# A change to a kernel

A Trainium2 kernel in raw Bass. Each change is traced through the code before it is run; then its result is given, and at the end why.

## The inputs

From the reference program:

~~~python
kernel_name = 'mk_rec_standalone_d1_rec_r8_0aeb01'
~~~

The reference program's inputs, by name, type and shape:

~~~text
r_group: int32 [512, 48]
L0_rec_person_embed: float32 [12501, 256]
L0_rec_first_embed: float32 [12500, 1]
L0_rec_p: float32 [256]
L0_rec_W1: float32 [256, 30]
L0_rec_b1: float32 [30]
L0_rec_W2: float32 [30, 1]
L0_rec_b2: float32 [1]
~~~

## The kernel

This version passes the check below.

~~~python
import concourse.bass as bass
from concourse import mybir
from contextlib import ExitStack
def group_scores_program(nc, r_group, table, p, w1, b1, w2, b2, sum_rows, gate_rows, out):
    F32, I32 = mybir.dt.float32, mybir.dt.int32
    ALU, ACT, AX = mybir.AluOpType, mybir.ActivationFunctionType, mybir.AxisListType
    P = 128
    B, G = r_group.shape
    PERSONS, WIDTH = table.shape
    D = WIDTH - 2
    FIRSTS = PERSONS - 1
    HID = w1.shape[1]
    CH = D // P
    PAIRS = G * (G - 1) // 2
    XH = 3
    HEADS = 2
    LEAD = XH + HEADS
    RN = G - LEAD
    ROWS = (RN - 1) // 2
    HALF = RN // 2 if RN % 2 == 0 else 0
    HALF_AT = ROWS * RN
    HEADS_AT = HALF_AT + HALF
    X_AT = HEADS_AT + sum(G - 1 - XH - a for a in range(HEADS))
    RING = G + ROWS
    QB = 4
    CT = P // QB
    U = CH * QB
    SEGS = 3
    SEG = PAIRS // SEGS
    OB = 2 * QB
    GT = OB * G // P
    STEP_QUADS = 4
    STEP_B = STEP_QUADS * QB
    STEPS = B // STEP_B
    HALF_TILE = P // 2
    TILE_ROWS = B * G // P
    SOON = 2 * GT
    SMALL = 2.0 ** -60
    ROWS_FIRST = -(-SEG // RN)
    ROWS_DVE = (14, 14, 14, 15)
    ROWS_DVE_LAST = (13, 13, 13, 13)
    GATE_STRIDE = CT // QB
    PQ = 2
    GATE_ROWS = max(SEGS, STEP_QUADS)
    QUARTER = SEG // QB
    TAIL = SEGS * CT
    EARLY_STEP = STEPS - 5
    FG = B // P
    LATE = P - STEP_B
    LAST_ORDER = (0, 2, 1)
    OCTS_BLOCK = P // OB
    IH = TILE_ROWS // 2
    assert D == CH * P and PAIRS == SEGS * SEG and SEG <= 512 and GT * P == OB * G and 2 * QB * G == 3 * P and 1 + HID <= CT
    assert STEPS * STEP_B == B and TILE_ROWS == STEPS * 2 * GT and X_AT + sum(G - 1 - a for a in range(XH)) == PAIRS
    assert GATE_ROWS <= GATE_STRIDE and STEP_QUADS == 2 * PQ and 2 * SEG <= X_AT and SEG + QUARTER <= 512
    assert ROWS_FIRST < min(ROWS_DVE + ROWS_DVE_LAST) and max(ROWS_DVE + ROWS_DVE_LAST) < ROWS
    with ExitStack() as ctx:
        def sb(name, shape, dt=F32):
            return ctx.enter_context(nc.sbuf_tensor(name, shape, dt))
        def psum(name, shape):
            return ctx.enter_context(nc.psum_tensor(name, shape, F32))
        def sem(name):
            return ctx.enter_context(nc.semaphore(name))
        ident = sb("ident", [P, P])
        spread = sb("spread", [P, P])
        weights = sb("weights", [P, CH, CT])
        bias1 = sb("bias1", [P, 1])
        w2_col = sb("w2_col", [P, 1])
        gate_w = sb("gate_w", [P, GATE_ROWS, CT])
        bias2 = sb("bias2", [P, 1])
        w2_all = sb("w2_all", [P, HID])
        w2_sum = sb("w2_sum", [P, 1])
        raw_soon = sb("raw_soon", [P, SOON], I32)
        soon = sb("soon", [P, SOON])
        soon_neg = sb("soon_neg", [P, SOON])
        soon_idx = sb("soon_idx", [P, SOON], I32)
        raw_rows = sb("raw_rows", [IH, 2, P], I32)
        rows_in = sb("rows_in", [IH, 2, P])
        rows_neg = sb("rows_neg", [IH, 2, P])
        rows_of_persons = sb("rows_of_persons", [IH, 2, P])
        person_idx = sb("person_idx", [P, TILE_ROWS], I32)
        from_end = sb("from_end", [P, TILE_ROWS], I32)
        firsts_table = sb("firsts_table", [P, TILE_ROWS, 2])
        firsts = sb("firsts", [P, TILE_ROWS])
        group_of = sb("group_of", [P, GT, P])
        oct_of = sb("oct_of", [P, OCTS_BLOCK])
        firsts_octs = sb("firsts_octs", [P, FG, OCTS_BLOCK])
        gathered = sb("gathered", [P, 2, GT, D + 2])
        ringed = sb("ringed", [P, STEP_QUADS, U, RING])
        pairs = sb("pairs", [P, 2, CH, QB, X_AT])
        scaled_w = sb("scaled_w", [P, 2, CH, QB, XH, CT])
        hidden = sb("hidden", [P, STEP_QUADS, PAIRS])
        gates = sb("gates", [P, 2, PQ, QUARTER])
        all_sums = sb("all_sums", [P, FG, PAIRS])
        all_gates = sb("all_gates", [P, FG, PAIRS])
        last_gates = sb("last_gates", [TAIL, SEG])
        last_sums = sb("last_sums", [TAIL, SEG])
        stat = sb("stat", [P, 5, FG])
        DEN, NUM, RDEN, FIRST, TOTAL = range(5)
        last_stat = sb("last_stat", [TAIL, 2])
        last_rden = sb("last_rden", [P, 1])
        result = sb("result", [FG, P])
        members = psum("members", [P, 2, 512])
        score = psum("score", [P, 2, SEGS, 512])
        gates_of = score[:, 0, 0:PQ, SEG:SEG + QUARTER]
        last_gates_of = members[0:TAIL, 0, P:P + SEG]
        last_ratio = members[:, 1, 3 * P:3 * P + 2]
        s_soon, s_rows, s_const, s_w2 = sem("s_soon"), sem("s_rows"), sem("s_const"), sem("s_w2")
        s_zero, s_ident0, s_ident = sem("s_zero"), sem("s_ident0"), sem("s_ident")
        s_scaled = sem("s_scaled")
        s_soon_idx, s_rows_ready, s_rowsT, s_idx = sem("s_soon_idx"), sem("s_rows_ready"), sem("s_rowsT"), sem("s_idx")
        s_gath_even = [sem("s_gath_even0"), sem("s_gath_even1")]
        s_gath_odd = [sem("s_gath_odd0"), sem("s_gath_odd1")]
        s_tabled = sem("s_tabled")
        s_firsts, s_by_oct = sem("s_firsts"), sem("s_by_oct")
        s_masks = sem("s_masks")
        s_members = sem("s_members")
        s_ringed = sem("s_ringed")
        s_first_seg = sem("s_first_seg")
        s_edve = sem("s_edve")
        s_eact = sem("s_eact")
        s_epool = sem("s_epool")
        s_score = sem("s_score")
        s_read = sem("s_read")
        s_sumout = [sem(f"s_sumout{q}") for q in range(STEP_QUADS)]
        s_gateout = [sem(f"s_gateout{h}") for h in range(2)]
        s_last_score = sem("s_last_score")
        s_last_hidden = sem("s_last_hidden")
        s_last_made = sem("s_last_made")
        s_last_tanh = sem("s_last_tanh")
        s_stat, s_last_stat, s_ratio = sem("s_stat"), sem("s_last_stat"), sem("s_ratio")
        s_early, s_late = sem("s_early"), sem("s_late")
        s_last_sums = sem("s_last_sums")
        s_exp, s_total, s_totalT, s_res, s_chain, s_out = (sem("s_exp"), sem("s_total"), sem("s_totalT"), sem("s_res"),
                                                           sem("s_chain"), sem("s_out"))
        def ring_from(q, k0, nk):
            a = ringed[:, q, 0:1, LEAD + k0:LEAD + 1 + k0]
            return bass.AP(a.tensor, a.offset, [a.ap[0], [RING, U], [1, nk], [1, RN]])
        def repeated(ring, nk):
            return bass.AP(ring.tensor, ring.offset, [ring.ap[0], ring.ap[1], [0, nk], [1, RN]])
        def rows_of(slot, k0, nk):
            return pairs[:, slot, :, :, (k0 - 1) * RN:(k0 - 1 + nk) * RN].rearrange("p c b (k i) -> p (c b) k i", i=RN)
        def steps(eng, body):
            body(0)
            with eng.Fori(1, STEPS - 1) as n:
                body(n)
            body(STEPS - 1)
        def is_first(n):
            return isinstance(n, int) and n == 0
        def is_last(n):
            return isinstance(n, int) and n == STEPS - 1
        def quads_to(n, q):
            return STEP_QUADS * n + q + 1
        def rows_dve(n, q):
            return (ROWS_DVE_LAST if is_last(n) else ROWS_DVE)[q]
        def is_last_quad(n, q):
            return is_last(n) and q == STEP_QUADS - 1
        def half_before(n, q):
            if q == 0 and not is_first(n):
                return n - 1, 1
            if q == PQ and not is_last(n):
                return n, 0
            return None
        def beyond(n, q):
            return is_last(n) and q >= STEP_QUADS
        with nc.Block() as block:
            @block.sync
            def _(sp):
                flat = r_group.rearrange("b i -> (b i)")
                sp.dma_start(raw_soon[:, :], flat[0:SOON * P].rearrange("(j r) -> r j", r=P),
                             allow_slow_non_contiguous=True).then_inc(s_soon, 16)
                sp.dma_start(raw_rows[:, :, :], flat.rearrange("(h n r) -> n h r", h=2, r=P)).then_inc(s_rows, 16)
                sp.wait_ge(s_zero, 1)
                sp.dma_start(weights[:, :, 1:1 + HID], w1.rearrange("(c p) h -> p c h", p=P)).then_inc(s_const, 16)
                sp.dma_start(weights[:, :, 0:1], p.rearrange("(c p a) -> p c a", p=P, a=1),
                             allow_slow_non_contiguous=True).then_inc(s_const, 16)
                for t in range(QB):
                    sp.dma_start(bias1[CT * t + 1:CT * t + 1 + HID, :], b1.rearrange("(h a) -> h a", a=1)).then_inc(s_const, 16)
                    sp.dma_start(w2_col[CT * t + 1:CT * t + 1 + HID, :], w2).then_inc(s_const, 16)
                sp.dma_start(bias2[:, :], b2.rearrange("(a n) -> a n", a=1).broadcast_to([P, 1])).then_inc(s_const, 16)
                sp.dma_start(w2_all[:, :], w2.rearrange("h a -> a h").broadcast_to([P, HID])).then_inc(s_const, 16)
                def fetch_early(steps_done, done, pieces):
                    for s in s_gateout:
                        sp.wait_ge(s, 16 * PQ * SEGS * steps_done)
                    for s in s_sumout:
                        sp.wait_ge(s, 16 * steps_done)
                    for place, rows in pieces:
                        sp.dma_start(place, rows).then_inc(done, 16)
                whole = P * (FG - 1)
                def store_gates(n, h):
                    for qq in range(PQ):
                        quad_rows = gate_rows[bass.ds(STEP_B * n + QB * (PQ * h + qq), QB), :]
                        for s in range(SEGS):
                            part = quad_rows[:, s * SEG:(s + 1) * SEG].rearrange("t (j w) -> j t w", w=QUARTER)
                            sp.dma_start(part, gates[s:P:GATE_STRIDE, h, qq, :]).then_inc(s_gateout[h], 16)
                def step(n):
                    for q in range(STEP_QUADS):
                        if is_last(n) and q == 1:
                            fetch_early(STEPS - 1, s_late, [(dst[0:LATE, FG - 1, :], rows[whole:whole + LATE, :])
                                                            for dst, rows in ((all_gates, gate_rows), (all_sums, sum_rows))])
                        if is_last_quad(n, q):
                            for i, s in enumerate(LAST_ORDER):
                                sp.wait_ge(s_last_hidden, i + 1)
                                sp.dma_start(last_sums[CT * s + q:CT * (s + 1):GATE_STRIDE, :],
                                             hidden[0:P:CT, q, s * SEG:(s + 1) * SEG]).then_inc(s_last_sums, 16)
                            continue
                        sp.wait_ge(s_read, quads_to(n, q))
                        if is_last(n):
                            for s in range(SEGS):
                                sp.dma_start(last_sums[CT * s + q:CT * (s + 1):GATE_STRIDE, :],
                                             hidden[0:P:CT, q, s * SEG:(s + 1) * SEG]).then_inc(s_last_sums, 16)
                        else:
                            sp.dma_start(sum_rows[bass.ds(STEP_B * n + QB * q, QB), :],
                                         hidden[0:P:CT, q, :]).then_inc(s_sumout[q], 16)
                        if half_before(n, q):
                            store_gates(*half_before(n, q))
                step(0)
                with sp.Fori(1, EARLY_STEP) as n:
                    step(n)
                fetch_early(STEPS - P // STEP_B, s_early,
                            [(dst[:, 0:FG - 1, :], rows[0:whole, :].rearrange("(g p) w -> p g w", p=P))
                             for dst, rows in ((all_gates, gate_rows), (all_sums, sum_rows))])
                with sp.Fori(EARLY_STEP, STEPS - 1) as n:
                    step(n)
                step(STEPS - 1)
                sp.wait_ge(s_res, 1)
                sp.dma_start(out.rearrange("(g p) -> g p", p=P), result[:, :]).then_inc(s_out, 16)
                sp.wait_ge(s_out, 16)
            @block.gpsimd
            def _(pool):
                def gather(o, tiles, done):
                    for j in tiles:
                        tile = GT * o + j
                        idx = (soon_idx if tile < SOON else person_idx)[:, tile:tile + 1]
                        nc.gpsimd.indirect_dma_start(
                            gathered[:, o % 2, j, :], None, table[:, :],
                            bass.IndirectOffsetOnAxis(ap=idx, axis=0)).then_inc(done[o % 2], 16)
                def gather_even(o):
                    gather(o, range(GT - 1), s_gath_even)
                def gather_odd(o):
                    gather(o, (GT - 1,), s_gath_odd)
                def multiply(n, q):
                    quad = STEP_QUADS * n + q
                    pool.wait_ge(s_ringed, quad + 1)
                    if quad >= 2:
                        pool.wait_ge(s_score, quad - 1)
                    k0 = rows_dve(n, q) + 1
                    nc.gpsimd.tensor_tensor(rows_of(q % 2, k0, ROWS + 1 - k0),
                                            repeated(ringed[:, q, :, LEAD:G], ROWS + 1 - k0),
                                            ring_from(q, k0, ROWS + 1 - k0), ALU.mult).then_inc(s_epool, 1)
                nc.gpsimd.memset(ident[:, :], 0.0).then_inc(s_ident0, 1)
                pool.wait_ge(s_ident0, 1)
                nc.gpsimd.affine_select(out=ident[:, :], in_=ident[:, :], compare_op=ALU.not_equal, fill=1.0,
                                        base=0, pattern=[[-1, P]], channel_multiplier=1).then_inc(s_ident, 1)
                pool.wait_ge(s_soon_idx, 1)
                for o in range(2):
                    gather_even(o)
                    gather_odd(o)
                for n in range(STEPS):
                    for q in range(STEP_QUADS):
                        multiply(n, q)
                        o = 2 * n + (q + 1) // 2 + 1
                        if n == 0 and q == 1:
                            pool.wait_ge(s_idx, 1)
                        if 2 <= o < 2 * STEPS:
                            (gather_even if q % 2 else gather_odd)(o)
                nc.gpsimd.memset(group_of[:, :, :], 1.0)
                nc.gpsimd.memset(oct_of[:, :], 1.0)
                nc.gpsimd.memset(spread[:, :], 0.0).then_inc(s_ident0, 1)
                pool.wait_ge(s_ident0, 2)
                groups8 = group_of[:, :, :].rearrange("p j (o g) -> p j o g", g=OB)
                nc.gpsimd.affine_select(out=groups8, in_=groups8, compare_op=ALU.is_ge, fill=0.0, base=0,
                                        pattern=[[P, GT], [0, OCTS_BLOCK], [-G, OB]], channel_multiplier=1)
                nc.gpsimd.affine_select(out=oct_of[:, :], in_=oct_of[:, :], compare_op=ALU.is_ge, fill=0.0, base=0,
                                        pattern=[[-OB, OCTS_BLOCK]], channel_multiplier=1).then_inc(s_ident0, 1)
                pool.wait_ge(s_ident0, 3)
                nc.gpsimd.affine_select(out=groups8, in_=groups8, compare_op=ALU.is_ge, fill=0.0, base=G - 1,
                                        pattern=[[-P, GT], [0, OCTS_BLOCK], [G, OB]], channel_multiplier=-1)
                nc.gpsimd.affine_select(out=oct_of[:, :], in_=oct_of[:, :], compare_op=ALU.is_ge, fill=0.0, base=OB - 1,
                                        pattern=[[OB, OCTS_BLOCK]], channel_multiplier=-1).then_inc(s_masks, 1)
                last_of = spread[:, LATE:P].rearrange("p (q t) -> p q t", t=QB)
                for s in range(SEGS):
                    nc.gpsimd.affine_select(out=last_of, in_=last_of, compare_op=ALU.not_equal, fill=1.0, base=-CT * s,
                                            pattern=[[-1, STEP_QUADS], [-GATE_STRIDE, QB]],
                                            channel_multiplier=1).then_inc(s_ident0, 1)
                    pool.wait_ge(s_ident0, 4 + s)
            @block.vector
            def _(dve):
                chain = [0]
                def link(ins):
                    chain[0] += 1
                    ins.then_inc(s_chain, 1)
                    dve.wait_ge(s_chain, chain[0])
                def person_rows(idx, rows, neg, raw):
                    nc.vector.tensor_scalar(neg, raw, 0.0, None, ALU.is_lt)
                    link(nc.vector.tensor_scalar(rows, raw, float(PERSONS - 1), float(-PERSONS), ALU.min, ALU.max))
                    return nc.vector.scalar_tensor_tensor(out=idx, in0=neg, scalar=float(PERSONS), in1=rows,
                                                          op0=ALU.mult, op1=ALU.add)
                nc.vector.memset(bias1[:, :], 0.0)
                nc.vector.memset(gate_w[:, :, :], 0.0)
                nc.vector.memset(w2_col[:, :], 0.0)
                nc.vector.memset(weights[:, :, :], 0.0).then_inc(s_zero, 1)
                dve.wait_ge(s_soon, 16)
                person_rows(soon_idx[:, :], soon[:, :], soon_neg[:, :], raw_soon[:, :]).then_inc(s_soon_idx, 1)
                dve.wait_ge(s_rows, 16)
                link(nc.vector.tensor_copy(rows_in[:, :, :], raw_rows[:, :, :]))
                person_rows(rows_of_persons[:, :, :], rows_of_persons[:, :, :], rows_neg[:, :, :],
                            rows_in[:, :, :]).then_inc(s_rows_ready, 1)
                nc.vector.memset(last_sums[:, :], 0.0)
                nc.vector.memset(stat[:, NUM, :], 0.0)
                nc.vector.memset(stat[:, DEN, :], 0.0)
                dve.wait_ge(s_rowsT, 1)
                nc.vector.tensor_copy(person_idx[:, :], members[:, 1, 0:TILE_ROWS])
                nc.vector.tensor_copy(from_end[:, :], members[:, 1, TILE_ROWS:2 * TILE_ROWS]).then_inc(s_idx, 1)
                dve.wait_ge(s_const, 16 * (2 * QB + 4))
                link(nc.vector.tensor_reduce(out=w2_sum[:, :], in_=w2_all[:, :], axis=AX.X, op=ALU.add))
                link(nc.vector.tensor_scalar(w2_sum[:, :], w2_sum[:, :], 0.25, None, ALU.mult))
                nc.vector.scalar_tensor_tensor(out=bias2[:, :], in0=bias2[:, :], scalar=0.5, in1=w2_sum[:, :],
                                               op0=ALU.mult, op1=ALU.add)
                nc.vector.tensor_scalar(weights[:, :, 0:1], weights[:, :, 0:1], SMALL, None, ALU.mult)
                nc.vector.tensor_scalar(weights[:, :, 1:1 + HID], weights[:, :, 1:1 + HID], 0.5, None, ALU.mult)
                for t in range(QB):
                    own = gate_w[CT * t:CT * (t + 1), 0:1, GATE_STRIDE * t:GATE_STRIDE * t + 1]
                    own = bass.AP(own.tensor, own.offset, [own.ap[0], [CT + 1, GATE_ROWS]])
                    one = w2_col[CT * t:CT * (t + 1), :]
                    one = bass.AP(one.tensor, one.offset, [one.ap[0], [0, GATE_ROWS]])
                    nc.vector.tensor_scalar(own, one, 0.25, None, ALU.mult)
                nc.vector.tensor_scalar(bias1[:, :], bias1[:, :], 0.5, None, ALU.mult).then_inc(s_scaled, 1)
                def step(n):
                    for q in range(STEP_QUADS):
                        dve.wait_ge(s_ringed, quads_to(n, q))
                        if not (is_first(n) and q < 2):
                            dve.wait_ge(s_score, quads_to(n, q - 2))
                        here = members[:, q % 2, 0:U * G].rearrange("p (u i) -> p u i", i=G)
                        for c in range(CH):
                            head = here[:, c * QB:(c + 1) * QB, 0:XH]
                            nc.vector.tensor_tensor(
                                scaled_w[:, q % 2, c, :, :, :],
                                bass.AP(head.tensor, head.offset, list(head.ap) + [[0, CT]]),
                                bass.AP(weights[:, c, :].tensor, weights[:, c, :].offset,
                                        [weights[:, c, :].ap[0], [0, QB], [0, XH], [1, CT]]), ALU.mult)
                        for k0, nk, done in ((1, ROWS_FIRST, s_first_seg),
                                             (1 + ROWS_FIRST, rows_dve(n, q) - ROWS_FIRST, s_edve)):
                            nc.vector.tensor_tensor(rows_of(q % 2, k0, nk), repeated(here[:, :, LEAD:G], nk),
                                                    ring_from(q, k0, nk), ALU.mult).then_inc(done, 1)
                dve.wait_ge(s_scaled, 1)
                steps(dve, step)
                dve.wait_ge(s_tabled, 2 * STEPS)
                link(nc.vector.tensor_copy(firsts[:, :], firsts_table[:, :, 0]))
                nc.vector.copy_predicated(firsts[:, :], from_end[:, :], firsts_table[:, :, 1]).then_inc(s_firsts, 1)
                def pooled(g, num, sums, weight):
                    dve.wait_ge(s_exp, g + 1)
                    link(nc.vector.tensor_tensor_reduce(out=sums, in0=sums, in1=weight, scale=1.0, scalar=0.0,
                                                        op0=ALU.mult, op1=ALU.add, accum_out=num))
                for g in range(FG - 1):
                    pooled(g, stat[:, NUM, g:g + 1], all_sums[:, g, :], all_gates[:, g, :])
                pooled(FG - 1, stat[0:LATE, NUM, FG - 1:FG], all_sums[0:LATE, FG - 1, :], all_gates[0:LATE, FG - 1, :])
                dve.wait_ge(s_masks, 1)
                dve.wait_ge(s_by_oct, 1)
                octs = members[:, 1, 0:FG * OCTS_BLOCK].rearrange("p (g o) -> p g o", g=FG)
                mask = oct_of[:, :]
                mask = bass.AP(mask.tensor, mask.offset, [mask.ap[0], [0, FG], mask.ap[1]])
                nc.vector.tensor_tensor(firsts_octs[:, :, :], octs, mask, ALU.mult).then_inc(s_stat, 1)
                dve.wait_ge(s_stat, 1)
                link(nc.vector.tensor_reduce(out=stat[:, FIRST, :], in_=firsts_octs[:, :, :], axis=AX.X, op=ALU.add))
                link(nc.vector.tensor_scalar(stat[:, FIRST, :], stat[:, FIRST, :], SMALL, None, ALU.mult))
                link(nc.vector.reciprocal(stat[:, RDEN, 0:FG - 1], stat[:, DEN, 0:FG - 1]))
                link(nc.vector.tensor_tensor(stat[:, TOTAL, 0:FG - 1], stat[:, NUM, 0:FG - 1], stat[:, RDEN, 0:FG - 1], ALU.mult))
                link(nc.vector.tensor_tensor(stat[:, TOTAL, 0:FG - 1], stat[:, TOTAL, 0:FG - 1], stat[:, FIRST, 0:FG - 1], ALU.add))
                dve.wait_ge(s_last_sums, 16 * SEGS * STEP_QUADS)
                dve.wait_ge(s_exp, FG + 1)
                nc.vector.tensor_tensor_reduce(out=last_sums[:, :], in0=last_sums[:, :], in1=last_gates[:, :], scale=1.0,
                                               scalar=0.0, op0=ALU.mult, op1=ALU.add,
                                               accum_out=last_stat[:, 1:2]).then_inc(s_last_stat, 1)
                dve.wait_ge(s_ratio, 1)
                link(nc.vector.reciprocal(last_rden[:, :], last_ratio[:, 0:1]))
                nc.vector.scalar_tensor_tensor(out=stat[:, TOTAL, FG - 1:FG], in0=last_ratio[:, 1:2], scalar=last_rden[:, :],
                                               in1=stat[:, FIRST, FG - 1:FG], op0=ALU.mult, op1=ALU.add).then_inc(s_total, 1)
            @block.tensor
            def _(pe):
                pe.wait_ge(s_ident, 1)
                def transpose_quad(q, octs):
                    slot = q // 2
                    if q % 2 == 0:
                        pe.wait_ge(s_gath_even[slot], 16 * (GT - 1) * octs)
                        parts = ((0, 0, P, 0), (1, 0, HALF_TILE, P))
                    else:
                        pe.wait_ge(s_gath_odd[slot], 16 * octs)
                        parts = ((2, 0, P, HALF_TILE), (1, HALF_TILE, P, 0))
                    for c in range(CH):
                        for j, p0, p1, col in parts:
                            last = nc.tensor.transpose(members[:, q % 2, c * QB * G + col:c * QB * G + col + p1 - p0],
                                                       gathered[p0:p1, slot, j, c * P:(c + 1) * P], ident[p0:p1, p0:p1])
                    last.then_inc(s_members, 1)
                pe.wait_ge(s_rows_ready, 1)
                for k, rows in enumerate((rows_of_persons, rows_neg)):
                    for h in range(2):
                        last = nc.tensor.transpose(members[:, 1, (2 * k + h) * IH:(2 * k + h + 1) * IH], rows[:, h, :],
                                                   ident[0:IH, 0:IH])
                last.then_inc(s_rowsT, 1)
                transpose_quad(0, 1)
                pe.wait_ge(s_idx, 1)
                transpose_quad(1, 1)
                pe.wait_ge(s_scaled, 1)
                def make_gates(h):
                    for qq in range(PQ):
                        for s in range(SEGS):
                            for j in range(QB):
                                at = s * SEG + j * QUARTER
                                nc.tensor.matmul(gates_of[CT * j:CT * (j + 1), qq, :], gate_w[:, s, :],
                                                 hidden[:, PQ * h + qq, at:at + QUARTER],
                                                 start=(s == 0), stop=(s == SEGS - 1))
                def make_last_gates(q, s):
                    return nc.tensor.matmul(last_gates_of[CT * s:CT * (s + 1), :], gate_w[:, q, :],
                                            hidden[:, q, s * SEG:(s + 1) * SEG], start=(q == 0), stop=(q == STEP_QUADS - 1))
                def make_scores(q, s):
                    width = min(SEG, X_AT - s * SEG)
                    for c in range(CH):
                        for t in range(QB):
                            last = nc.tensor.matmul(score[CT * t:CT * (t + 1), q % 2, s, 0:width], weights[:, c, :],
                                                    pairs[:, q % 2, c, t, s * SEG:s * SEG + width],
                                                    start=(c == 0), stop=(c == CH - 1))
                    return last
                def make_head_scores(q):
                    col = X_AT - (SEGS - 1) * SEG
                    for a in range(XH):
                        for c in range(CH):
                            for t in range(QB):
                                nc.tensor.matmul(score[CT * t:CT * (t + 1), q % 2, SEGS - 1, col:col + G - 1 - a],
                                                 scaled_w[:, q % 2, c, t, a, :], ringed[:, q, c * QB + t, a + 1:G],
                                                 start=(c == 0), stop=(c == CH - 1))
                        col += G - 1 - a
                def step(n):
                    for q in range(STEP_QUADS):
                        if not (is_first(n) and q < 2):
                            pe.wait_ge(s_read, quads_to(n, q - 2))
                        pe.wait_ge(s_first_seg, quads_to(n, q))
                        first = make_scores(q, 0)
                        make_head_scores(q)
                        if is_last_quad(n, q):
                            first.then_inc(s_last_score, 1)
                            for earlier in range(q):
                                pe.wait_ge(s_read, quads_to(n, earlier))
                                for s in range(SEGS):
                                    make_last_gates(earlier, s)
                            pe.wait_ge(s_epool, quads_to(n, q))
                            pe.wait_ge(s_eact, quads_to(n, q))
                            make_scores(q, 2).then_inc(s_last_score, 1)
                            pe.wait_ge(s_edve, quads_to(n, q))
                            make_scores(q, 1).then_inc(s_last_score, 1)
                            continue
                        if half_before(n, q):
                            pe.wait_ge(s_read, quads_to(n, q - 1))
                            make_gates(half_before(n, q)[1])
                        pe.wait_ge(s_edve, quads_to(n, q))
                        if not beyond(n, q + 2):
                            transpose_quad((q + 2) % STEP_QUADS, n + 1 if q < 2 else n + 2)
                        pe.wait_ge(s_epool, quads_to(n, q))
                        make_scores(q, 1)
                        pe.wait_ge(s_eact, quads_to(n, q))
                        make_scores(q, 2).then_inc(s_score, 1)
                steps(pe, step)
                pe.wait_ge(s_firsts, 1)
                pe.wait_ge(s_masks, 1)
                for j in range(GT):
                    last = nc.tensor.matmul(members[:, 1, 0:2 * STEPS], group_of[:, j, :], firsts[:, j:TILE_ROWS:GT],
                                            start=(j == 0), stop=(j == GT - 1))
                last.then_inc(s_by_oct, 1)
                for i, s in enumerate(LAST_ORDER):
                    pe.wait_ge(s_last_hidden, i + 1)
                    make_last_gates(STEP_QUADS - 1, s).then_inc(s_last_made, 1)
                pe.wait_ge(s_stat, 1)
                nc.tensor.matmul(last_ratio, ident[:, :], stat[:, DEN:NUM + 1, FG - 1], start=True, stop=False)
                pe.wait_ge(s_last_stat, 1)
                pe.wait_ge(s_ident0, 6)
                nc.tensor.matmul(last_ratio, spread[0:TAIL, :], last_stat[:, :], start=False, stop=True).then_inc(s_ratio, 1)
                pe.wait_ge(s_total, 1)
                nc.tensor.matmul(members[0:FG, 1, 0:P], stat[:, TOTAL, :], ident[:, :], start=True,
                                 stop=True).then_inc(s_totalT, 1)
            @block.scalar
            def _(act):
                def ring_quad(n, q):
                    act.wait_ge(s_members, quads_to(n, q))
                    if q % 2:
                        slot, o = q // 2, 2 * n + q // 2
                        nc.scalar.copy(firsts_table[:, bass.ds(GT * o, GT), :], gathered[:, slot, :, D:D + 2]).then_inc(s_tabled, 1)
                    if not is_first(n):
                        act.wait_ge(s_edve, quads_to(n - 1, q))
                        act.wait_ge(s_epool, quads_to(n - 1, q))
                    here = members[:, q % 2, 0:U * G].rearrange("p (u i) -> p u i", i=G)
                    nc.scalar.copy(ringed[:, q, :, 0:G], here)
                    nc.scalar.copy(ringed[:, q, :, G:RING], here[:, :, LEAD:LEAD + ROWS]).then_inc(s_ringed, 1)
                def head_rows(n, q):
                    act.wait_ge(s_ringed, quads_to(n, q))
                    col = HEADS_AT
                    for a in range(XH, LEAD):
                        for c in range(CH):
                            for t in range(QB):
                                u = c * QB + t
                                last = nc.scalar.activation(pairs[:, q % 2, c, t, col:col + G - 1 - a],
                                                            ringed[:, q, u, a + 1:G], ACT.Copy,
                                                            scale=ringed[:, q, u, a:a + 1])
                        col += G - 1 - a
                    last.then_inc(s_eact, 1)
                for q in range(2):
                    ring_quad(0, q)
                for q in range(2):
                    head_rows(0, q)
                act.wait_ge(s_scaled, 1)
                def read_gates(n, h):
                    if not is_first(n):
                        act.wait_ge(s_gateout[h], 16 * PQ * SEGS * n)
                    return nc.scalar.activation(gates[:, h, :, :], gates_of, ACT.Tanh, bias=bias2[:, :])
                def weigh(place, den):
                    nc.scalar.activation(place, place, ACT.Exp, scale=0.5, accum_out=den).then_inc(s_exp, 1)
                def step(n):
                    for q in range(STEP_QUADS):
                        after = (n, q + 2) if q < 2 else (n + 1, q - 2)
                        if not beyond(n, q + 2):
                            ring_quad(*after)
                        if is_last_quad(n, q):
                            continue
                        if not is_first(n):
                            act.wait_ge(s_sumout[q], 16 * n)
                        act.wait_ge(s_score, quads_to(n, q))
                        last = nc.scalar.activation(hidden[:, q, :].rearrange("p (s w) -> p s w", s=SEGS),
                                                    score[:, q % 2, :, 0:SEG], ACT.Tanh, bias=bias1[:, :])
                        if half_before(n, q):
                            last = read_gates(*half_before(n, q))
                        last.then_inc(s_read, 1)
                        if not beyond(n, q + 2):
                            head_rows(*after)
                step(0)
                with act.Fori(1, STEPS - 3) as n:
                    step(n)
                for g in range(FG - 1):
                    step(STEPS - 3 + g)
                    if g == 0:
                        act.wait_ge(s_early, 32)
                    if g < FG - 2:
                        weigh(all_gates[:, g, :], stat[:, DEN, g:g + 1])
                act.wait_ge(s_sumout[STEP_QUADS - 1], 16 * (STEPS - 1))
                for i, s in enumerate(LAST_ORDER):
                    act.wait_ge(s_last_score, i + 1)
                    nc.scalar.activation(hidden[:, STEP_QUADS - 1, s * SEG:(s + 1) * SEG], score[:, 1, s, 0:SEG], ACT.Tanh,
                                         bias=bias1[:, :]).then_inc(s_last_hidden, 1)
                    if i == 0:
                        weigh(all_gates[:, FG - 2, :], stat[:, DEN, FG - 2:FG - 1])
                act.wait_ge(s_last_made, SEGS)
                nc.scalar.activation(last_gates[:, :], last_gates_of, ACT.Tanh, bias=bias2[0:TAIL, :]).then_inc(s_last_tanh, 1)
                act.wait_ge(s_late, 32)
                weigh(all_gates[0:LATE, FG - 1, :], stat[0:LATE, DEN, FG - 1:FG])
                act.wait_ge(s_last_tanh, 1)
                weigh(last_gates[:, :], last_stat[:, 0:1])
                act.wait_ge(s_totalT, 1)
                nc.scalar.activation(result[:, :], members[0:FG, 1, 0:P], ACT.Tanh, scale=0.5 / SMALL).then_inc(s_res, 1)
_INS = ['r_group', 'L0_rec_person_embed', 'L0_rec_first_embed', 'L0_rec_p', 'L0_rec_W1', 'L0_rec_b1', 'L0_rec_W2', 'L0_rec_b2']
def kernel(**inputs):
    import numpy as _np
    import concourse.bacc as _bacc
    from concourse import mybir as _mybir
    from concourse.bass_utils import run_bass_kernel_spmd as _run
    nc = _bacc.Bacc("TRN2", target_bir_lowering=False, num_devices=1)
    person, first = _np.asarray(inputs['L0_rec_person_embed']), _np.asarray(inputs['L0_rec_first_embed'])
    laid_out = {'r_group': inputs['r_group'],
                'table': _np.concatenate([person, _np.concatenate([first, first[-1:]]),
                                          _np.concatenate([first[:1], first])], axis=1)}
    for name in _INS[3:]:
        laid_out[name] = inputs[name]
    arrays, args = {}, []
    for name, value in laid_out.items():
        a = _np.ascontiguousarray(value)
        arrays[f"in_{name}_dram"] = a
        args.append(nc.dram_tensor(f"in_{name}_dram", a.shape, _mybir.dt.from_np(a.dtype), kind="ExternalInput").ap())
    groups, members = inputs['r_group'].shape
    scratch = (groups, members * (members - 1) // 2)
    for name in ("sum_rows", "gate_rows"):
        args.append(nc.dram_tensor(name, scratch, _mybir.dt.float32, kind="Internal").ap())
    args.append(nc.dram_tensor("out_0_dram", (groups,), _mybir.dt.float32, kind="ExternalOutput").ap())
    group_scores_program(nc, *args)
    r = _run(nc, [arrays], core_ids=[0])
    return r.results[0]["out_0_dram"]
~~~

## The check

Each version is built for the chip and then run in the instruction-level simulator with its race detector on. The run must end, and the outputs must be finite and agree with the reference within bounds. A version can fail by a data race, a semaphore race, a deadlock, NaN or inf, wrong values, a read of memory that it has not written, or a refusal by the build. The simulator fills memory that was never written with NaN and refuses most reads of bytes that still belong to an earlier tile.

## Change 1, to the kernel above

~~~diff
--- before.py
+++ after.py
@@ -12,7 +12,7 @@
     HID = w1.shape[1]
     CH = D // P
     PAIRS = G * (G - 1) // 2
-    XH = 3
+    XH = 7
     HEADS = 2
     LEAD = XH + HEADS
     RN = G - LEAD
@@ -37,8 +37,8 @@
     SOON = 2 * GT
     SMALL = 2.0 ** -60
     ROWS_FIRST = -(-SEG // RN)
-    ROWS_DVE = (14, 14, 14, 15)
-    ROWS_DVE_LAST = (13, 13, 13, 13)
+    ROWS_DVE = (12, 13, 12, 12)
+    ROWS_DVE_LAST = (11, 11, 11, 11)
     GATE_STRIDE = CT // QB
     PQ = 2
     GATE_ROWS = max(SEGS, STEP_QUADS)
@@ -456,8 +456,8 @@
                         if not beyond(n, q + 2):
                             transpose_quad((q + 2) % STEP_QUADS, n + 1 if q < 2 else n + 2)
                         pe.wait_ge(s_epool, quads_to(n, q))
+                        pe.wait_ge(s_eact, quads_to(n, q))
                         make_scores(q, 1)
-                        pe.wait_ge(s_eact, quads_to(n, q))
                         make_scores(q, 2).then_inc(s_score, 1)
                 steps(pe, step)
                 pe.wait_ge(s_firsts, 1)
~~~

### Trace

1. The diff, in order.
- `XH = 7` changes LEAD, RN, ROWS, HALF_AT, HEADS_AT, X_AT, RING and ROWS_FIRST, and with them `pairs`, `scaled_w`, `ringed` and the columns of `score`.
- `ROWS_DVE` and `ROWS_DVE_LAST` change the DVE/Pool split in `pairs`.
- The PE wait on `s_eact` moves ahead of `make_scores(q, 1)`.

2. Shapes. `2 * QB * G == 3 * P` gives G=48, so PAIRS=1128, SEG=376, GT=3, CT=32. New values: LEAD=9, RN=39, ROWS=19, HALF=0, HALF_AT=HEADS_AT=741. The heads give 40+39=79, so X_AT=820. The X heads give 47+46+45+44+43+42+41=308, and 820+308=1128, so that assert holds. `2 * SEG <= X_AT` is 752<=820. ROWS_FIRST=ceil(376/39)=10; the smallest DVE count is 11 and the largest 13, below 19. Every printed assert touched by the change holds.

3. Does the ring still produce each pair once? RING=67. `ring_from` starts at LEAD+k0; its highest index is 9+19+38=66, inside 67. Index 48+j holds member 9+j through `here[:, :, LEAD:LEAD + ROWS]`. Distances 1..19 on an odd ring of 39 give 741 distinct pairs. `range(XH, LEAD)` handles a=7 and 8 at columns 741..780 and 781..819; `make_head_scores` handles a=0..6. Pair order changes, but sums and gates share it and the later reductions sum over all columns.

4. Who writes `pairs`? On a middle step with q=0, DVE writes rows 1..10 (0..389), then rows 11..12 (to 467); Pool starts at k0=13 and writes 7 rows to 740. At q=1 it is 3 DVE rows and 6 Pool rows. On the last step DVE writes 10 then 1, and Pool 8. An `nk` of 1 keeps a legal step/count pair. Pool and DVE both call `rows_dve`, and integer STEPS-1 reaches both, so no row is missing or doubled.

5. Segment 0 reads 0..375, covered by the first 390 columns and `s_first_seg`. Segment 1 reads 376..751, which now includes Activation's 741..751. Is that ordered? In the normal branch `pe.wait_ge(s_edve, ...)`, `pe.wait_ge(s_epool, ...)` and the moved `pe.wait_ge(s_eact, ...)` all precede `make_scores(q, 1)`. In the last quad, epool and eact precede segment 2, and edve precedes segment 1. Both branches close it. Segment 2 reads 752..819, only head columns, after eact.

6. Can the moved wait form a cycle? Between its old and new place stands only `make_scores(q, 1)`, which increments nothing. For quad 0, Activation runs `head_rows(0, 0)` before any score. For quad k>=2 it needs `s_score` of k-2 and `s_members` of k, both sent by PE before quad k. No new edge points back.

7. PSUM. For s=2 the width is min(376, 68)=68. Head columns start at 820-752=68 and end at 376, so the bank is filled exactly, up to where `gates_of` begins (376, banks 0 and 1). Does `start` clear an open group? Per a, each t owns one 32-partition quadrant and c completes before the next a; `make_scores(q, 2)` starts afterwards. The Trainium skill's PSUM page says first_mm clears bits, not data, over that bank and quadrants, so finished head columns survive. Slot reuse waits on `s_read` of q-2.

8. `scaled_w` has seven heads. Its three operands all cover [QB, 7, 32] after the partition dim; one input is PSUM, one SBUF, as the PSUM page allows for VectorE. PE reads after `s_first_seg`, incremented by a later instruction on the strict-FIFO DVE. The slot is rewritten only after `s_score` of q-2, which follows the head matmuls in PE program order.

9. Is `ringed` rewritten while the longer head scores read it? `ring_quad` for k+2 overwrites quad k-2 only after `s_members` k+2, signalled by PE transposes behind head scores k; MATMULs complete in order. DVE and Pool readers are covered by `s_edve` and `s_epool`; Activation's own older reads of k-2 precede the rewrite by many instructions, including its `s_score` waits for k-2, which needed `s_eact`. Closed. `members` is overwritten by PE only after `s_edve` of q, so the wider head read is covered.

10. Space: with CH=2 (384 of 512 `members` columns), `scaled_w` grows 8192 bytes, `pairs` shrinks 10880 and `ringed` 256. Net use falls.

11. No fault is found. The riskiest new access is segment 1 reading Activation's columns 741..751, closed by `pe.wait_ge(s_eact, quads_to(n, q))` before `make_scores(q, 1)` and by the eact wait in the last quad. A pass is forecast.

Verdict before the run: it passes the check (chance of passing: 91 in 100).

### Result

The version passed the check. It also gave the right result on a Trainium2 chip.

## Why change 1 passed

A near version failed with a data race:

~~~text
RaceCondition: Single-core race (core 0)
READ(pairs) without proper synchronization with prior op WRITE(pairs) which is Activation instruction #6, but this READ is only synchronized with Activation instructions through #2.
Prior Instruction I-2753 : ACT Activation wait:S[s_ringed]>=1 out=[dt.float32@pairs_set+741:[[13120, 128], [1, 40]]] in=[dt.float32@ringed_set+8:[[2144, 128], [1, 40]], 0, dt.float32@ringed_set+7:[[2144, 128], [1, 1]], 0] func=ActivationFunctionType.Copy 
[cut]
~~~

From that version to this one:

~~~diff
--- before.py
+++ after.py
@@ -457,6 +457,6 @@
                             transpose_quad((q + 2) % STEP_QUADS, n + 1 if q < 2 else n + 2)
                         pe.wait_ge(s_epool, quads_to(n, q))
+                        pe.wait_ge(s_eact, quads_to(n, q))
                         make_scores(q, 1)
-                        pe.wait_ge(s_eact, quads_to(n, q))
                         make_scores(q, 2).then_inc(s_score, 1)
                 steps(pe, step)
~~~

With G=48 and `XH = 7`, LEAD is 9, RN is 39 and ROWS is 19. HALF is 0, so `HEADS_AT` is 741. Segment 1 of the scores reads `pairs` columns 376..751, so its last eleven columns, 741..751, are head columns that Activation writes in `head_rows`. With `XH = 3` `HEADS_AT` was 903, so segment 1 read only DVE and Pool rows, and a wait on `s_eact` before segment 2 was enough.

The weakest place is therefore `make_scores(q, 1)` in the normal branch. `pe.wait_ge(s_eact, quads_to(n, q))` now stands before it, and `head_rows` increments `s_eact` on its last activation. The last quad already waits on `s_eact` before segments 2 and 1.

The near version had that wait after `make_scores(q, 1)`. Its message names an Activation write of 40 columns at `pairs_set+741`, scaled by `ringed_set+7`: head a=7, quad slot 0, first c and t. The read was ordered only through Activation instruction #2, while the write is #6. The reading instruction is cut, but it is likely the segment 1 matmul. The rule, from the message and the code, is that a read must be ordered after each earlier writer of its range, here by a wait that covers it.

The trace in hindsight. Step 5 decided it: it split columns 376..751 by writer and found Activation's 741..751 behind the moved wait. The recount agrees: the message's partition strides 13120 and 2144 equal 16*820 and 32*67, which also confirms the assumed CH=2, X_AT=820 and RING=67. The pass in the simulator settles step 6's question of a cycle there, and the bank sharing of step 7 as the checker sees it. The right result on the chip is a separate run, and it supports the same for that run.

To carry over. When a layout constant moves the boundary between regions of a shared buffer written by different engines, recompute which writers each consumer's fixed segment now spans, and check that a wait on each stands before that consumer in every branch, including the last-iteration one.
